# A change to a kernel

A Trainium2 kernel in raw Bass. Each change is traced through the code before it is run; then its result is given, and at the end why.

## The inputs

From the reference program:

~~~python
kernel_name = 'mk_adaln_d4_jaxref_r8_522ac5'
~~~

The reference program's inputs, by name, type and shape:

~~~text
L0_attn_x: float32 [16, 256, 128]
L0_attn_W_in: float32 [128, 512]
L0_attn_b_in: float32 [512]
L0_attn_conv_k: float32 [4, 1, 256]
L0_attn_conv_b: float32 [256]
L0_attn_A_log: float32 [256, 16]
L0_attn_W_xp: float32 [256, 48]
L0_attn_b_xp: float32 [48]
L0_attn_W_dt: float32 [16, 256]
L0_attn_b_dt: float32 [256]
L0_attn_D_ssm: float32 [256]
L0_attn_W_out: float32 [256, 128]
L0_attn_b_out: float32 [128]
L0_ffn_w_gate: float32 [352, 128]
L0_ffn_w_up: float32 [352, 128]
L0_ffn_w_down: float32 [128, 352]
L0_c: float32 [16, 128]
L0_wmod: float32 [128, 768]
L1_attn_Wq: float32 [128, 128]
L1_attn_bq: float32 [128]
L1_attn_Wk: float32 [128, 128]
L1_attn_bk: float32 [128]
L1_attn_Wv: float32 [128, 128]
L1_attn_bv: float32 [128]
L1_attn_Wo: float32 [128, 128]
L1_attn_bo: float32 [128]
L1_attn_lq1: float32 [16, 8]
L1_attn_lk1: float32 [16, 8]
L1_attn_lq2: float32 [16, 8]
L1_attn_lk2: float32 [16, 8]
L1_attn_gn_w: float32 [16, 8]
L1_attn_gn_b: float32 [16, 8]
L1_ffn_Wqkv: float32 [6, 128, 3072]
L1_ffn_q_scale: float32 [6, 64]
L1_ffn_k_scale: float32 [6, 64]
L1_ffn_Wo: float32 [6, 1024, 128]
L1_ffn_ln_g: float32 [6, 128]
L1_ffn_ln_b: float32 [6, 128]
L1_ffn_W1: float32 [6, 128, 682]
L1_ffn_b1: float32 [6, 682]
L1_ffn_W2: float32 [6, 341, 128]
L1_ffn_b2: float32 [6, 128]
L1_c: float32 [16, 128]
L1_wmod: float32 [128, 768]
L2_attn_Wq: float32 [128, 128]
L2_attn_bq: float32 [128]
L2_attn_Wk: float32 [128, 32]
L2_attn_bk: float32 [32]
L2_attn_Wv: float32 [128, 32]
L2_attn_bv: float32 [32]
L2_attn_Wo: float32 [128, 128]
L2_attn_bo: float32 [128]
L2_ffn_router_w: float32 [128, 8]
L2_ffn_router_b: float32 [8]
L2_ffn_routed_w1: float32 [8, 128, 64]
L2_ffn_routed_w3: float32 [8, 128, 64]
L2_ffn_routed_w2: float32 [8, 64, 128]
L2_ffn_shared_w1: float32 [2, 128, 64]
L2_ffn_shared_w3: float32 [2, 128, 64]
L2_ffn_shared_w2: float32 [2, 64, 128]
L2_c: float32 [16, 128]
L2_wmod: float32 [128, 768]
L3_attn_w_q: float32 [1024, 128]
L3_attn_w_k: float32 [1024, 128]
L3_attn_w_v: float32 [1024, 128]
L3_attn_w_o: float32 [128, 1024]
L3_ffn_w1: float32 [512, 128]
L3_ffn_b1: float32 [512]
L3_ffn_w2: float32 [128, 512]
L3_ffn_b2: float32 [128]
L3_c: float32 [16, 128]
L3_wmod: float32 [128, 768]
~~~

## The kernel

This version passes the check below. Parts that the changes do not touch are left out, as marked.

~~~python
import itertools
from contextlib import ExitStack
import numpy as np
import concourse.bass as bass
from concourse import mybir
P = 128
ALU = mybir.AluOpType
ACT = mybir.ActivationFunctionType
AX = mybir.AxisListType
F32 = mybir.dt.float32
BF16 = mybir.dt.bfloat16
I32 = mybir.dt.int32
# ... lines 13 to 33 left out
    core = Core()
    core.nc, core.ctx = nc, ctx
    core.B, core.S, core.D = x_in.shape
    def sb(name, shape, dt=F32):
        return ctx.enter_context(nc.sbuf_tensor(name, shape, dt))
    core.x = sb("x", [P, core.B, core.S])
    core.mod = sb("mod", [P, LAYERS, 6, core.B])
    core.ident = sb("ident", [P, P])
    core.mean_w = sb("mean_w", [P, P])
    core.center_w = sb("center_w", [P, P])
    core.eps = sb("eps", [P, 1])
    core.bf_raw = sb("bf_raw", [P, 2, 4, P])
    return core
def stage_load(core, T):
    nc, B, S = core.nc, core.B, core.S
    TT = B * S // P
    with ExitStack() as ctx:
        sg = Signals(nc, ctx, "ld")
# ... lines 52 to 85 left out
        def _(pool):
            pool.memset(core.ident[:, :], 0.0).then_inc(sg["zero"], 1)
# ... lines 88 to 90 left out
            pool.affine_select(out=core.ident[:, :], in_=core.ident[:, :], compare_op=ALU.not_equal, fill=1.0,
                               base=0, pattern=[[-1, P]], channel_multiplier=1).then_inc(sg["ident"], 1)
            pool.wait_ge(sg["ident"], 1)
            pool.wait_ge(sg["const"], 2)
            pool.tensor_tensor(core.center_w[:, :], core.ident[:, :], core.mean_w[:, :], ALU.subtract).then_inc(sg["const"], 1)
        @block.tensor
        def _(pe):
            pe.wait_ge(sg["ident"], 1)
            pe.wait_ge(sg["c_in"], 16 * LAYERS)
            pe.transpose(ps_c[:, :], c_rows[:, :], core.ident[0:LAYERS * B, 0:LAYERS * B]).then_inc(sg["c_turned"], 1)
# ... lines 101 to 115 left out
        def _(dve):
# ... lines 117 to 132 left out
            nc.vector.tensor_copy(graw[:, :, 1, :], mods[:, :, GATE_B, :]).then_inc(sg["gate"], 1)
            dve.wait_ge(sg["gate"], 1)
# ... lines 135 to 137 left out
            nc.vector.tensor_scalar(gsign[:, :, :, :], graw[:, :, :, :], 0.0, 2.0, ALU.is_ge, ALU.mult).then_inc(sg["gate"], 1)
            dve.wait_ge(sg["gate"], 2)
            nc.vector.tensor_scalar(gsign[:, :, :, :], gsign[:, :, :, :], -1.0, None, ALU.add).then_inc(sg["gate"], 1)
            dve.wait_ge(sg["gate"], 3)
# ... lines 142 to 144 left out
def stage_store(core, out):
    nc, B, S = core.nc, core.B, core.S
    TT = B * S // P
    groups = TT // 4
    with ExitStack() as ctx:
        sg = Signals(nc, ctx, "st")
# ... lines 151 to 175 left out
def wait(eng, sem, value):
    if not isinstance(value, int) or value > 0:
        eng.wait_ge(sem, value)
# ... lines 179 to 188 left out
class AdaNorm:
    def __init__(self, core, ctx, sg, layer, shift, scale, buffers=None):
        nc = core.nc
        self.core, self.sg, self.layer, self.shift, self.scale = core, sg, layer, shift, scale
        self.items = core.B // 2
        W = self.W = 2 * core.S
# ... lines 195 to 202 left out
    def pe(self, pe, between=lambda n: None):
        sg, core = self.sg, self.core
        for n in range(self.items + 1):
            between(n)
            if n < self.items:
                if n >= 4:
                    pe.wait_ge(sg["ln_normed"], n - 3)
                pe.matmul(self.cen[:, n % 4, :], core.center_w[:, :], self.x_item(n), start=True, stop=True).then_inc(sg["ln_centered"], 1)
            if n >= 1:
                m = n - 1
                if m >= 2:
                    pe.wait_ge(sg["ln_log"], m - 1)
                pe.wait_ge(sg["ln_square"], m + 1)
                pe.matmul(self.var[:, m % 2, :], core.mean_w[:, :], self.sq[:, m % 2, :], start=True, stop=True).then_inc(sg["ln_var"], 1)
    def act(self, act):
        nc, sg, core = self.core.nc, self.sg, self.core
        act.preload_act_table_set(LOG_EXP)
        for n in range(self.items + 1):
# ... lines 221 to 225 left out
            if n >= 1:
                m = n - 1
                act.wait_ge(sg["ln_var"], m + 1)
                if m >= 4:
                    act.wait_ge(sg["ln_normed"], m - 3)
# ... lines 231 to 233 left out
    def dve(self, dve, between=lambda n: None):
        nc, sg, core = self.core.nc, self.sg, self.core
        between(0)
        for m in range(self.items):
            between(m + 1)
            dve.wait_ge(sg["ln_rstd"], m + 1)
            h = self.h[:, 2 * m:2 * m + 2, :].rearrange("p b s -> p (b s)")
            nc.vector.tensor_tensor(h, self.cen[:, m % 4, :], self.rstd[:, m % 4, :], ALU.mult).then_inc(sg["ln_normed"], 1)
            dve.wait_ge(sg["ln_normed"], m + 1)
            for b in (2 * m, 2 * m + 1):
                last = nc.vector.tensor_scalar(self.h[:, b, :], self.h[:, b, :], core.mod[:, self.layer, self.scale, b:b + 1],
                                               core.mod[:, self.layer, self.shift, b:b + 1], ALU.mult, ALU.add)
            last.then_inc(sg["h"], 1)
def add_residual(core, sg, dve, n, tmp, b, layer, gate):
    xb = core.x[:, bass.ds(b, 1), :].rearrange("p b s -> p (b s)")
    return core.nc.vector.scalar_tensor_tensor(out=xb, in0=tmp, scalar=core.mod[:, layer, gate, bass.ds(b, 1)],
                                               in1=xb, op0=ALU.mult, op1=ALU.add)
# ... lines 251 to 255 left out
class SmallHeads:
    H, DH = 16, 8
    def __init__(self, core, ctx, sg, name, causal, v_cols):
        nc, S = core.nc, core.S
        self.core, self.sg, self.causal, self.v_cols = core, sg, causal, v_cols
        def sb(n, shape, dt=F32):
            return ctx.enter_context(nc.sbuf_tensor(f"{name}_{n}", shape, dt))
        def psum(n, shape, dt=F32):
            return ctx.enter_context(nc.psum_tensor(f"{name}_{n}", shape, dt))
# ... lines 265 to 284 left out
    def pool_consts(self, pool):
        sg, nc = self.sg, self.core.nc
# ... lines 287 to 292 left out
        pool.tensor_copy(self.identb[:, :], self.core.ident[:, :]).then_inc(sg["mask"], 1)
    def pe(self, pe, n, j):
        sg, H = self.sg, self.H
        def scores(h):
            g, r = h // 4, 32 * (h % 4)
            wait(pe, sg["exp"], H * n + h - 2)
            for qt in range(2):
                ks = self.keys(qt)
                last = pe.matmul(self.ps_s[:, h % 3, qt, 0:ks], self.q[r:r + 8, j, g, qt * P:(qt + 1) * P],
                                 self.k[r:r + 8, j, g, 0:ks], start=True, stop=not self.causal, tile_position=(r, 0))
                if self.causal:
                    last = pe.matmul(self.ps_s[:, h % 3, qt, ks - P:ks], self.identb[:, :], self.mask[:, :],
                                     start=False, stop=True)
            last.then_inc(sg["scores"], 1)
        def turn(h):
            pe.wait_ge(sg["exp"], H * n + h + 1)
            wait(pe, sg["probT"], H * n + h - 1)
            for qt, kt in self.blocks:
                last = pe.transpose(self.ps_t[:, h % 2, kt, qt * P:(qt + 1) * P],
                                    self.prob[:, h % 3, qt, kt * P:(kt + 1) * P], self.core.ident[:, :])
            last.then_inc(sg["turned"], 1)
        def values(h):
            pe.wait_ge(sg["probT"], H * n + h + 1)
            if h == 0:
                wait(pe, sg["heads_out"], n)
            for qt in range(2):
                kts = [kt for a, kt in self.blocks if a == qt]
                for kt in kts:
                    last = pe.matmul(self.ps_o[:, qt, h, :], self.probT[:, h % 2, kt, qt * P:(qt + 1) * P],
                                     self.v_of(j, kt, h), start=(kt == kts[0]), stop=(kt == kts[-1]))
            last.then_inc(sg["values"], 1)
        for s in range(H + 3):
            if s < H:
                scores(s)
            if 2 <= s < H + 2:
                turn(s - 2)
            if s >= 3:
                values(s - 3)
    def dve(self, dve, n, j):
        nc, sg, H = self.core.nc, self.sg, self.H
        def copy(h):
            dve.wait_ge(sg["turned"], H * n + h + 1)
            wait(dve, sg["values"], H * n + h - 1)
            if self.causal:
                nc.vector.tensor_copy(self.probT[:, h % 2, 0, :], self.ps_t[:, h % 2, 0, :])
                nc.vector.tensor_copy(self.probT[:, h % 2, 1, P:2 * P], self.ps_t[:, h % 2, 1, P:2 * P]).then_inc(sg["probT"], 1)
            else:
                nc.vector.tensor_copy(self.probT[:, h % 2, :, :], self.ps_t[:, h % 2, :, :]).then_inc(sg["probT"], 1)
        for s in range(H + 2):
            if s < H:
                dve.wait_ge(sg["scores"], H * n + s + 1)
                if s == 0:
                    wait(dve, sg["exp"], H * (n - 1))
                if self.causal:
                    for qt in range(2):
                        last = nc.vector.tensor_reduce(self.nmax[:, j, s, qt:qt + 1], self.ps_s[:, s % 3, qt, 0:self.keys(qt)],
                                                       AX.X, ALU.max, negate=True)
                else:
                    last = nc.vector.tensor_reduce(self.nmax[:, j, s, :], self.ps_s[:, s % 3, :, :], AX.X, ALU.max, negate=True)
                last.then_inc(sg["max"], 1)
            if s >= 2:
                copy(s - 2)
    def act(self, act, n, j):
        nc, sg, H = self.core.nc, self.sg, self.H
# ... lines 357 to 367 left out
        nc, sg, H = self.core.nc, self.sg, self.H
# ... lines 369 to 377 left out
def shape_constants(T):
    f32 = np.float32
    out = {}
    S, DH, H = T["L0_attn_x"].shape[1], 8, 16
# ... lines 382 to 409 left out
    E = T["L2_ffn_router_w"].shape[1]
# ... lines 411 to 472 left out
def stage_binary_ffn(core, T):
    nc, B, S = core.nc, core.B, core.S
    H = T["L3_ffn_w1"].shape[0]
    HT = H // P
    W = 2 * S
    with ExitStack() as ctx:
        sg = Signals(nc, ctx, "bf")
        def sb(name, shape, dt=F32):
            return ctx.enter_context(nc.sbuf_tensor("bf_" + name, shape, dt))
        def psum(name, shape, dt=F32):
            return ctx.enter_context(nc.psum_tensor("bf_" + name, shape, dt))
        ps_w = psum("ps_w", [P, 2, HT, P])
        ln = AdaNorm(core, ctx, sg, 3, SHIFT_B, SCALE_B)
# ... lines 486 to 495 left out
        items = B // 2
# ... lines 497 to 503 left out
        def _(pe):
# ... lines 505 to 513 left out
            pe.wait_ge(sg["ln_normed"], items)
            pe.wait_ge(sg["h"], items)
# ... lines 516 to 577 left out
        self.nc, self.sg, self.name = core.nc, sg, name
# ... lines 579 to 587 left out
        nc, sg, name = self.nc, self.sg, self.name
# ... lines 589 to 594 left out
        sg, name = self.sg, self.name
# ... lines 596 to 600 left out
        nc, sg, name, shape = self.nc, self.sg, self.name, [P, self.blocks, 16]
# ... lines 602 to 638 left out
def stage_fp4_ffn(core, T):
    nc, B, S = core.nc, core.B, core.S
    I = T["L0_ffn_w_gate"].shape[0]
# ... lines 642 to 645 left out
    with ExitStack() as ctx:
        sg = Signals(nc, ctx, "fp")
        def sb(name, shape, dt=F32):
            return ctx.enter_context(nc.sbuf_tensor("fp_" + name, shape, dt))
        def psum(name, shape, dt=F32):
            return ctx.enter_context(nc.psum_tensor("fp_" + name, shape, dt))
        ln = AdaNorm(core, ctx, sg, 0, SHIFT_B, SCALE_B)
# ... lines 653 to 662 left out
        gate = sb("gate", [P, 2, I])
# ... lines 664 to 693 left out
        def _(pool):
# ... lines 695 to 697 left out
            def first():
# ... lines 699 to 706 left out
        def _(pe):
# ... lines 708 to 713 left out
            def turn_weights():
                pe.wait_ge(sg["qw_done"], 1)
                m = 0
                for k in range(2):
                    for t in range(IT):
                        wait(pe, sg["wT"], m - 1)
                        src = wraw[:, (k * IT + t) * DB:(k * IT + t + 1) * DB, :].rearrange(flat)
                        pe.transpose((ps_t, ps_o)[m % 2][:, 0:P], src, core.ident[:, :]).then_inc(sg["w_turned"], 1)
                        m += 1
                for t in range(IT):
                    pe.wait_ge(sg["wT"], m - 1)
                    pe.transpose((ps_t, ps_o)[m % 2][0:rows[t], 0:P], down[:, t * P:t * P + rows[t]], core.ident[:, :]).then_inc(sg["w_turned"], 1)
                    m += 1
                pe.wait_ge(sg["wT"], m)
            def project(n):
# ... lines 729 to 739 left out
                last.then_inc(sg["up"], 1)
# ... lines 741 to 752 left out
            def first():
                ln.pe(pe)
                pe.wait_ge(sg["ln_normed"], B // 2)
# ... lines 756 to 769 left out
        def _(act):
            def fixed(n, j):
                wait(act, sg["h_turned"], n - 1)
                act.copy(h_fixed[:, j, :], ln.h[:, bass.ds(n, 1), :].rearrange("p b s -> p (b s)")).then_inc(sg["h_fixed"], 1)
            def tokens(n):
                act.wait_ge(sg["h_turned"], n + 1)
                wait(act, sg["qx_done"], n)
                act.copy(h_tok[:, :, :].rearrange(flat), ps_a[:, 0:S]).then_inc(sg["h_tok"], 1)
                qx.act(act, n, h_tok[:, :, :], sg["h_tok"])
            def weights():
                m = 0
                for k in range(2):
                    for t in range(IT):
                        act.wait_ge(sg["w_turned"], m + 1)
                        act.copy(wgu[:, k, t * P:t * P + rows[t]], (ps_t, ps_o)[m % 2][:, 0:rows[t]]).then_inc(sg["wT"], 1)
                        m += 1
                for t in range(IT):
                    act.wait_ge(sg["w_turned"], m + 1)
                    act.copy(wd[0:rows[t], t, :], (ps_t, ps_o)[m % 2][0:rows[t], 0:P]).then_inc(sg["wT"], 1)
                    m += 1
            def gates(n):
                act.wait_ge(sg["qx_taken"], n + 1)
                wait(act, sg["up"], n)
                act.copy(hqT[:, :, :].rearrange(flat), ps_b[:, 0:S]).then_inc(sg["hqT"], 1)
                act.wait_ge(sg["up"], n + 1)
                wait(act, sg["hid"], n)
                nc.scalar.activation(gate[:, :, :], ps_g[:, :, 0:I], ACT.Silu).then_inc(sg["silu"], 1)
            def hidden_turned(n, tiles=range(IT)):
                wait(act, sg["out"], n)
                for t in tiles:
                    act.wait_ge(sg["qh_taken"], IT * n + t + 1)
                    act.copy(hidT[0:rows[t], t, :], ps_t[0:rows[t], 0:S]).then_inc(sg["hidT"], 1)
            def first():
# ... lines 803 to 828 left out
        def _(dve):
# ... lines 830 to 832 left out
            def hidden(n):
                dve.wait_ge(sg["silu"], n + 1)
                wait(dve, sg["qh_sign"], n)
                nc.vector.tensor_tensor(hid[:, :, :], gate[:, :, :], ps_u[:, :, 0:I], ALU.mult).then_inc(sg["hid"], 1)
# ... lines 837 to 845 left out
            def first():
# ... lines 847 to 870 left out
def stage_gqa_attention(core, T):
    nc, B, S = core.nc, core.B, core.S
    H, DH, R, K, TOP = 16, 8, 4, 32, 16
    PAIRS, GROUPS = H // 2 * B, H // R * B
    ITEM = H // 2
    SLOTS = ITEM * (B + 4)
    with ExitStack() as ctx:
        sg = Signals(nc, ctx, "gq")
        def sb(name, shape, dt=F32):
            return ctx.enter_context(nc.sbuf_tensor("gq_" + name, shape, dt))
        def psum(name, shape, dt=F32):
            return ctx.enter_context(nc.psum_tensor("gq_" + name, shape, dt))
        ln = AdaNorm(core, ctx, sg, 2, SHIFT_A, SCALE_A)
# ... lines 884 to 911 left out
        LOADS = 9
        block = ctx.enter_context(nc.Block())
        @block.sync
        def _(sp):
# ... lines 916 to 921 left out
            sp.dma_start(bv[:, :], T["L2_attn_bv"].rearrange("(a n) -> a n", a=1).to_broadcast([P, 32])).then_inc(sg["w_in"], 16)
# ... lines 923 to 926 left out
        def _(pool):
# ... lines 928 to 935 left out
            pool.wait_ge(sg["w_in"], 16 * LOADS)
# ... lines 937 to 959 left out
        def _(pe):
            ln.pe(pe)
            pe.wait_ge(sg["ln_normed"], B // 2)
            pe.wait_ge(sg["h"], B // 2)
            pe.wait_ge(sg["w_in"], 16 * LOADS)
# ... lines 965 to 1032 left out
            def turn_out(G):
                pe.wait_ge(sg["o_sb"], G + 1)
                pe.wait_ge(sg["q_shifted"], min(G + 4, GROUPS))
# ... lines 1036 to 1049 left out
            for slot in range(SLOTS):
# ... lines 1051 to 1068 left out
                first, second = due(slot, 3, 1, PAIRS), due(slot, 8, 1, PAIRS)
# ... lines 1070 to 1077 left out
        def _(act):
            ln.act(act)
            act.wait_ge(sg["w_in"], 16 * LOADS)
# ... lines 1081 to 1096 left out
            def out_copy(G):
# ... lines 1098 to 1100 left out
                act.copy(o_sb[:, G % 2, :], ps_o[:, 0, :]).then_inc(sg["o_sb"], 1)
            def feat(n):
# ... lines 1103 to 1105 left out
                act.copy(o_feat[:, n % 2, :], ps_i[:, 0, :]).then_inc(sg["o_feat"], 1)
# ... lines 1107 to 1124 left out
        def _(dve):
            ln.dve(dve)
            dve.wait_ge(sg["w_in"], 16 * LOADS)
# ... lines 1128 to 1145 left out
            def maxima(p):
                G = p // 2
                dve.wait_ge(sg["scores"], 2 * (p + 1))
                if p % 2 == 0 and G >= 2:
                    dve.wait_ge(sg["max_turned"], G - 1)
                if p >= 1:
                    dve.wait_ge(sg["row_max"], 4 * p)
                for side in range(2):
                    c = 32 * (2 * (p % 2) + side) + TOP
                    for qt in range(2):
                        last = nc.vector.tensor_tensor_reduce(
                            out=masked[:, side, qt, P * (1 - qt):S], in0=ps_s[:, side, qt, 0:P * (qt + 1)], in1=mask[:, P * (1 - qt):S],
                            scale=1.0, scalar=-3e38, op0=ALU.add, op1=ALU.max,
                            accum_out=nmax[:, G % 2, qt, c:c + 1]).then_inc(sg["row_max"], 1)
# ... lines 1160 to 1193 left out
def stage_diff_attention(core, T):
    nc, B, S = core.nc, core.B, core.S
    H, DH, R, K = 16, 8, 4, 32
    PAIRS, GROUPS = H // 2 * B, H // R * B
    ITEM = H // 2
    SLOTS = ITEM * (B + 4)
    with ExitStack() as ctx:
        sg = Signals(nc, ctx, "df")
        def sb(name, shape, dt=F32):
            return ctx.enter_context(nc.sbuf_tensor("df_" + name, shape, dt))
        def psum(name, shape, dt=F32):
            return ctx.enter_context(nc.psum_tensor("df_" + name, shape, dt))
        ln = AdaNorm(core, ctx, sg, 1, SHIFT_A, SCALE_A)
# ... lines 1207 to 1236 left out
        LOADS = 8
        block = ctx.enter_context(nc.Block())
        @block.sync
        def _(sp):
# ... lines 1241 to 1244 left out
            sp.dma_start(bv[:, :], T["L1_attn_bv"].rearrange("(a n) -> a n", a=1).to_broadcast([P, P])).then_inc(sg["w_in"], 16)
# ... lines 1246 to 1255 left out
        def _(pe):
            ln.pe(pe)
            pe.wait_ge(sg["ln_normed"], B // 2)
            pe.wait_ge(sg["h"], B // 2)
            pe.wait_ge(sg["w_in"], 16 * LOADS)
# ... lines 1261 to 1320 left out
            def turn_out(G):
                pe.wait_ge(sg["o_sb"], G + 1)
                pe.wait_ge(sg["q_shifted"], min(G + 4, GROUPS))
# ... lines 1324 to 1344 left out
            for slot in range(SLOTS):
# ... lines 1346 to 1352 left out
                if (G := due(slot, 11, 2, GROUPS)) is not None:
                    weigh(G)
                if (G := due(slot, 13, 2, GROUPS)) is not None:
# ... lines 1356 to 1364 left out
                first, second = due(slot, 3, 1, PAIRS), due(slot, 8, 1, PAIRS)
                for half in range(2):
                    for side in range(2):
                        if first is not None:
                            scores(first, side, half)
# ... lines 1370 to 1373 left out
        def _(act):
# ... lines 1375 to 1377 left out
            act.wait_ge(sg["w_in"], 16 * LOADS)
# ... lines 1379 to 1396 left out
            def out_copy(G):
# ... lines 1398 to 1400 left out
                act.copy(o_sb[:, G % 2, :], ps_o[:, 0, :]).then_inc(sg["o_sb"], 1)
# ... lines 1402 to 1420 left out
            for slot in range(SLOTS):
# ... lines 1422 to 1424 left out
                if (G := due(slot, 12, 2, GROUPS)) is not None:
# ... lines 1426 to 1437 left out
        def _(dve):
            dve.wait_ge(sg["w_in"], 16 * LOADS)
# ... lines 1440 to 1468 left out
            def maxima(p):
                G = p // 2
                dve.wait_ge(sg["scores"], 2 * (p + 1))
                if p % 2 == 0 and G >= 2:
                    dve.wait_ge(sg["max_turned"], G - 1)
                for side in range(2):
                    last = nc.vector.tensor_reduce(nmax[:, G % 2, :, 32 * (2 * (p % 2) + side) + DH], ps_s[:, side, :, :], AX.X,
                                                   ALU.max, negate=True)
                last.then_inc(sg["max"], 1)
# ... lines 1478 to 1481 left out
            def normalise(G):
# ... lines 1483 to 1489 left out
                for t in range(2):
                    last = nc.vector.tensor_tensor(o_tok[:, n % 2, t, 32 * g:32 * g + 32].rearrange("p (r d) -> p r d", r=R),
                                                   turned[:, t, :, 0:DH],
                                                   recip[:, G % 2, t, :].rearrange("p (r a) -> p r a", a=1).to_broadcast([P, R, DH]), ALU.mult)
# ... lines 1494 to 1510 left out
            for slot in range(SLOTS):
# ... lines 1512 to 1516 left out
                if (G := due(slot, 6, 2, GROUPS)) is not None:
                    shift(G)
                if (G := due(slot, 13, 2, GROUPS)) is not None:
# ... lines 1520 to 1526 left out
                if (p := due(slot, 3, 1, PAIRS)) is not None:
                    maxima(p)
def stage_causal_attention(core, T):
    nc, B, S = core.nc, core.B, core.S
    OT = T["L3_attn_w_q"].shape[0] // P
    INV = float(OT * P) ** -0.5
    with ExitStack() as ctx:
        sg = Signals(nc, ctx, "ca")
        def sb(name, shape, dt=F32):
            return ctx.enter_context(nc.sbuf_tensor("ca_" + name, shape, dt))
        def psum(name, shape, dt=F32):
            return ctx.enter_context(nc.psum_tensor("ca_" + name, shape, dt))
        ln = AdaNorm(core, ctx, sg, 3, SHIFT_A, SCALE_A)
# ... lines 1540 to 1589 left out
        def _(pe):
# ... lines 1591 to 1596 left out
            pe.wait_ge(sg["ln_normed"], B // 2)
# ... lines 1598 to 1602 left out
            def scores(n, j):
                pe.wait_ge(sg["q"], n + 1)
                for t in range(2):
                    last = pe.transpose(ps_m[:, j, 0, t * P:(t + 1) * P], h_fixed[:, j, t * P:(t + 1) * P], core.ident[:, :])
# ... lines 1607 to 1611 left out
            def turn(n, j):
                pe.wait_ge(sg["normed"], n + 1)
                wait(pe, sg["probT"], n - 1)
                for m in range(3):
                    last = pe.transpose(ps_t[:, j, m, :], prob[:, j, m, :], core.ident[:, :])
# ... lines 1617 to 1640 left out
        def _(act):
            ln.act(act)
            def queries(n, j):
                act.wait_ge(sg["queries"], n + 1)
                wait(act, sg["scores"], n - 1)
                act.copy(q[:, j, :], ps_m[:, j, 1, :]).then_inc(sg["q"], 1)
            def tokens(n, j):
                act.wait_ge(sg["h_turned"], n + 1)
                wait(act, sg["mixed"], n - 1)
                act.copy(h_tok[:, j, :, :].rearrange("p a b -> p (a b)"), ps_m[:, j, 0, :]).then_inc(sg["h_tok"], 1)
# ... lines 1651 to 1655 left out
            def turned(n, j):
                act.wait_ge(sg["turned"], n + 1)
                wait(act, sg["mixed"], n - 1)
                act.copy(probT[:, j, :, :], ps_t[:, j, 0:3, :]).then_inc(sg["probT"], 1)
            def mixed(n, j):
                act.wait_ge(sg["mixed"], n + 1)
                wait(act, sg["out"], n - 1)
                act.copy(mix[:, j, :], ps_c[:, j, 0, :]).then_inc(sg["mix"], 1)
# ... lines 1664 to 1676 left out
        def _(dve):
# ... lines 1678 to 1682 left out
            def maxima(n, j):
                dve.wait_ge(sg["scores"], n + 1)
                wait(dve, sg["turned"], n - 1)
                nc.vector.scalar_tensor_tensor(out=prob[:, j, :, :].rearrange("p a b -> p (a b)"),
                                               in0=ps_s[:, j, 0:3, :].rearrange("p a b -> p (a b)"), scalar=INV,
                                               in1=mask[:, :, :].rearrange("p a b -> p (a b)"), op0=ALU.mult,
                                               op1=ALU.add).then_inc(sg["masked"], 1)
                dve.wait_ge(sg["masked"], n + 1)
                wait(dve, sg["exp"], n - 1)
                nc.vector.tensor_reduce(nmax[:, j, 0:1], prob[:, j, 0, :], AX.X, ALU.max, negate=True)
                nc.vector.tensor_reduce(nmax[:, j, 1:2], prob[:, j, 1:3, :].rearrange("p a b -> p (a b)"), AX.X, ALU.max,
                                        negate=True).then_inc(sg["max"], 1)
# ... lines 1695 to 1705 left out
            def step(k, j):
                if live(k - SCORE):
                    maxima(k - SCORE, 1 - j)
# ... lines 1709 to 1713 left out
def stage_local_transformer(core, T):
    nc, B, S = core.nc, core.B, core.S
# ... lines 1716 to 1723 left out
    with ExitStack() as ctx:
        sg = Signals(nc, ctx, "lt")
        def sb(name, shape, dt=F32):
            return ctx.enter_context(nc.sbuf_tensor("lt_" + name, shape, dt))
        def psum(name, shape, dt=F32):
            return ctx.enter_context(nc.psum_tensor("lt_" + name, shape, dt))
        z = sb("z", [P, 2, WINDOWS, 8, WIN])
        parts = z[:, :, :, :, :].rearrange("p a w i q -> p (a w i q)").rearrange("p (k w) -> p k w", k=8)
        ln = AdaNorm(core, ctx, sg, 1, SHIFT_B, SCALE_B, [parts[:, 0:2, :], parts[:, 2:6, :]])
# ... lines 1733 to 1770 left out
        ps = psum("ps", [P, 4, 2 * 512])
        X0, X1, X2, X3 = (ps[:, i, :] for i in range(4))
# ... lines 1773 to 1803 left out
        def _(sp):
# ... lines 1805 to 1816 left out
            def front_weights(l):
# ... lines 1818 to 1820 left out
                sp.dma_start(scales[:, :, :, :].rearrange("p a b d -> p (a b d)"),
                             T["L1_scales"][one, :].to_broadcast([P, 4 * DH])).then_inc(sg["front_in"], 16)
# ... lines 1823 to 1881 left out
        def _(pool):
# ... lines 1883 to 1890 left out
            def ident_at(r):
                return core.ident[r:r + WIN, r:r + WIN].rearrange("p (w i) -> p w i", w=1)
            for r in range(0, P, WIN):
                first, last = (0, 1) if r % 64 else (1, 4)
                pool.tensor_copy(place[r:r + WIN, WIN * first:WIN * last].rearrange("p (w i) -> p w i", i=WIN),
                                 ident_at(r).to_broadcast([WIN, last - first, WIN])).then_inc(sg["zeros"], 1)
            pool.wait_ge(sg["zeros"], 10)
            for t in range(2):
                pool.tensor_copy(mask[:, t, :, :], maskf[:, t, :, :].to_broadcast([P, H // 2, 2 * WIN])).then_inc(sg["zeros"], 1)
# ... lines 1900 to 1904 left out
            def unit_length(m, u):
                pool.wait_ge(sg["added"], 4 * m.n + u + 1)
                pool.wait_ge(sg["rnorm"], 4 * m.n + u + 1)
                pool.tensor_tensor(qk[:, u, :, :], qk[:, u, :, :], rnorm[:, u, :, :].to_broadcast([P, H, DH]),
                                   ALU.mult).then_inc(sg["qk"], 1)
            def normalize(m, t):
                pool.wait_ge(sg["recip"], 2 * m.n + t + 1)
                pool.tensor_tensor(prob[:, t, :, :], prob[:, t, :, :], total[:, t, :, :].to_broadcast([P, H, 2 * WIN]),
# ... lines 1913 to 1928 left out
        def _(pe):
# ... lines 1930 to 1933 left out
            pe.wait_ge(sg["ln_normed"], B // 2)
# ... lines 1935 to 1947 left out
            def turn_qk(m, u, to):
                pe.wait_ge(sg["qk"], 4 * m.n + u + 1)
                for g in range(H // 2):
                    last = pe.transpose(to[:, P * g:P * g + P], qk[:, u, 2 * g:2 * g + 2, :].rearrange("p a b -> p (a b)"), core.ident[:, :])
# ... lines 1952 to 1967 left out
            def turn_x(m, to):
                for i, w in enumerate(EARLY):
                    last = pe.transpose(to[:, P * i:P * i + P], xs[:, m.j, WIN * w:WIN * w + P], core.ident[:, :])
                last.then_inc(sg["x_turned"], 1)
            def turn_p(m, t, to):
                pe.wait_ge(sg["prob"], 2 * m.n + t + 1)
                for i in range(H // 2):
                    last = pe.transpose(to[:, P * i:P * i + P], prob[:, t, 2 * i:2 * i + 2, :].rearrange("p a c -> p (a c)"), core.ident[:, :])
                last.then_inc(sg["p_turned"], 1)
            def weigh(m, i, to):
                t, pair = i // 2, i % 2
                for w in (2 * pair, 2 * pair + 1):
                    for k in range(2):
                        r, c = 64 * k, 512 * k + 256 * (w % 2)
                        copy, i_w = window(4 * t + w, k)
                        last = pe.matmul(to[:, c:c + 256], xw[r:r + 64, copy, i_w, :],
# ... lines 1984 to 1999 left out
            def up(n, k, to):
                for t in range(FT):
                    c = FF * (1 - k) + P * t
                    last = pe.matmul(to[0:frows[t], S * t:S * t + S], w_1[:, c:c + frows[t]], xn[:, :], start=True, stop=True)
                last.then_inc(sg["f_up"], 1)
# ... lines 2005 to 2009 left out
            def body(back, front, layer_ends=False):
# ... lines 2011 to 2057 left out
                if n:
# ... lines 2059 to 2062 left out
                    up(n, 0, X3)
# ... lines 2064 to 2067 left out
                if n:
                    up(n, 1, X1)
# ... lines 2070 to 2101 left out
        def _(act):
# ... lines 2103 to 2120 left out
            def turned_qk(m, u, src):
# ... lines 2122 to 2125 left out
                act.copy(dst, src.rearrange("p (g s) -> p g s", s=P)).then_inc(sg["qkT"], 1)
# ... lines 2127 to 2129 left out
            def turned_p(m, t, src):
                act.wait_ge(sg["p_turned"], 2 * m.n + t + 1)
                act.wait_ge(sg["z_made"], 8 * m.n + 4 * t - 4)
                act.copy(probT[:, t, :, :].rearrange("p i q -> p (i q)"), src).then_inc(sg["pT"], 1)
            def turned_x(m):
# ... lines 2135 to 2137 left out
                act.copy(xw[:, 0, :, :].rearrange("p w d -> p (w d)"), X3[:, 0:4 * P]).then_inc(sg["xw"], 1)
            def weighed(n, i, src):
# ... lines 2140 to 2142 left out
                act.copy(dst, src.rearrange("p (k c) -> p k c", k=2)).then_inc(sg["z"], 1)
# ... lines 2144 to 2203 left out
            def next_layer(l, back, front):
                body(back, front)
                for k in range(2):
                    act.wait_ge(sg["fold_made"], 2 * (l + 1))
                    act.copy(fold[:, k, :, :].rearrange("p g n -> p (g n)"), (X1, X3)[k]).then_inc(sg["folded"], 1)
# ... lines 2209 to 2213 left out
        def _(dve):
# ... lines 2215 to 2220 left out
            def rotate(m, u):
# ... lines 2222 to 2226 left out
                nc.vector.tensor_tensor(qk[:, u, :, :], src, table[:, t, a, 0, :, :].to_broadcast([P, H, DH]), ALU.mult)
                dve.wait_ge(sg["added"], 4 * m.n + u - 1)
                for k in range(2):
                    last = nc.vector.tensor_tensor(rot[:, u % 2, :, HD * k:HD * k + HD], src[:, :, HD * (1 - k):HD * (1 - k) + HD],
                                                   table[:, t, a, 1, :, HD * k:HD * k + HD].to_broadcast([P, H, HD]), ALU.mult)
# ... lines 2232 to 2236 left out
            def softmax(m, t, src):
# ... lines 2238 to 2242 left out
                nc.vector.tensor_tensor(prob[:, t, :, :], s, nmax[:, t, :, :].to_broadcast([P, H, 2 * WIN]), ALU.subtract).then_inc(sg["s_read"], 1)
# ... lines 2244 to 2333 left out
def stage_mamba(core, T):
    nc, B, S = core.nc, core.B, core.S
    C2 = T["L0_attn_conv_b"].shape[0]
    CT = C2 // P
    R = T["L0_attn_W_dt"].shape[0]
# ... lines 2339 to 2344 left out
    with ExitStack() as ctx:
        sg = Signals(nc, ctx, "mb")
        def sb(name, shape, dt=F32):
            return ctx.enter_context(nc.sbuf_tensor("mb_" + name, shape, dt))
        def psum(name, shape, dt=F32):
            return ctx.enter_context(nc.psum_tensor("mb_" + name, shape, dt))
        ln = AdaNorm(core, ctx, sg, 0, SHIFT_A, SCALE_A)
        w_in = sb("w_in", [P, 4, P])
# ... lines 2353 to 2386 left out
        LOADS = 19
# ... lines 2388 to 2391 left out
        def run(eng, ahead, here, phase, back, early):
            def item(n, j, more=True, early_too=True):
                first = isinstance(n, int) and n == 0
                for g in range(G):
# ... lines 2396 to 2400 left out
                    if not first:
# ... lines 2402 to 2419 left out
        def _(sp):
# ... lines 2421 to 2443 left out
            def phase(n, j, g):
                if g == 4:
# ... lines 2446 to 2454 left out
                    for name, low, high in (("b_soon", 0, SOON), ("b_late", SOON, N)):
                        sp.dma_start(bs[:, j, 0, low:high, :].rearrange("p n s -> p (n s)"),
                                     rows[j:j + 1, S * low:S * high].to_broadcast([P, S * (high - low)])).then_inc(sg[name], 16)
            run(sp, idle, idle, phase, idle, idle)
        @block.gpsimd
        def _(pool):
# ... lines 2461 to 2464 left out
            pool.wait_ge(sg["w_in"], 16 * LOADS)
            for t in range(CT):
                for k in range(TAPS):
                    pool.tensor_tensor(taps[:, k, t, :], core.ident[:, :], kern[:, k, t:t + 1].to_broadcast([P, P]), ALU.mult)
                last = pool.tensor_tensor(skip[:, t, :], core.ident[:, :], cols[:, 2, t:t + 1].to_broadcast([P, P]), ALU.mult)
            last.then_inc(sg["diagonals"], 1)
            pool.tensor_copy(sel[:, :], staged).then_inc(sg["sel"], 1)
            def ahead(n, j, g):
# ... lines 2473 to 2477 left out
                pool.tensor_tensor(drive[:, g % 2, :, :, :], u[:, j, :, :, :].to_broadcast([P, CT, 2, S]),
                                   bs[:, j, :, 2 * g:2 * g + 2, :].to_broadcast([P, CT, 2, S]), ALU.mult).then_inc(sg["drive"], 1)
# ... lines 2480 to 2510 left out
        def _(pe):
            ln.pe(pe)
            pe.wait_ge(sg["ln_normed"], B // 2)
            pe.wait_ge(sg["h"], B // 2)
            pe.wait_ge(sg["w_in"], 16 * LOADS)
# ... lines 2516 to 2524 left out
            def summed(n, j, g):
# ... lines 2526 to 2528 left out
                for k in range(2):
                    last = pe.matmul(ps_y[:, :], core.ident[:, :], read[:, g % 2, :, k, :], start=(g == 0 and k == 0),
# ... lines 2531 to 2591 left out
        def _(act):
            ln.act(act)
            act.wait_ge(sg["w_in"], 16 * LOADS)
# ... lines 2595 to 2655 left out
        def _(dve):
            ln.dve(dve)
            dve.wait_ge(sg["ln_normed"], B // 2)
            nc.vector.memset(decay[:, :, :, :, :], 0.0).then_inc(sg["first_zero"], 1)
            dve.wait_ge(sg["w_in"], 16 * LOADS)
            dve.wait_ge(sg["A_exp"], 1)
            nc.vector.tensor_scalar(A[:, :, :], A[:, :, :], -1.0, None, ALU.mult).then_inc(sg["A"], 1)
            def here(n, j, g):
# ... lines 2664 to 2673 left out
                nc.vector.tensor_tensor(read[:, g % 2, :, :, :], state[:, g % 2, :, :, :],
                                        ps_n[:, :, :, :].to_broadcast([P, CT, 2, S]), ALU.mult).then_inc(sg["read"], 1)
# ... lines 2676 to 2688 left out
def stage_moe(core, T):
    nc, B, S = core.nc, core.B, core.S
    E = T["L2_ffn_router_w"].shape[1]
    PAIRS = E // 2 + 1
    GATED = PAIRS - 1
    W = 2 * S
    GROUPS = 4
    with ExitStack() as ctx:
        sg = Signals(nc, ctx, "mo")
        def sb(name, shape, dt=F32):
# ... lines 2699 to 2704 stand in the diff
        TT = EACH * W // P
        wr = sb("wr", [P, E])
        br = sb("br", [P, 1, E])
        rank = sb("rank", [P, 1, E])
        w13 = sb("w13", [P, 2, PAIRS, P])
        w2 = sb("w2", [P, PAIRS, P])
        gatesT = sb("gatesT", [E, items, W])
        gate_b = sb("gate_b", [P, 3, GATED, W])
        rows = nc.dram_tensor("mo_rows", [items, E * W], F32).ap()
        logit = sb("logit", [P, GROUPS, TT, E])
        rest = sb("rest", [P, GROUPS, TT, E])
        cand = sb("cand", [P, GROUPS, TT, E])
        best = sb("best", [P, GROUPS, 2, TT, E])
        top = sb("top", [P, GROUPS, 2, TT, 1])
        ctop = sb("ctop", [P, GROUPS, TT, 1])
        gate = sb("gate", [P, GROUPS, TT, E])
# ... lines 2721 to 2731 stand in the diff
            item = (q + 3) // PAIRS
            return (item, item + 1) if (q + 3) % PAIRS == 0 and item % EACH == 0 and EACH <= item < items else ()
# ... lines 2734 to 2742 stand in the diff
                sp.wait_ge(sg["gateT"], i + 1)
                sp.dma_start(rows[i:i + 1, :].rearrange("a (x w) -> (a x) w", x=E), gatesT[:, i, :]).then_inc(sg["rows"], 16)
                sp.wait_ge(sg["rows"], 16 * (i + 1))
                if i >= 3:
                    sp.wait_ge(sg["hid"], GATED * (i - 2))
                for k in range(2):
                    sp.dma_start(gate_b[64 * k:64 * k + 64, i % 3, :, :].rearrange("p e w -> p (e w)"),
# ... lines 2750 to 2775 stand in the diff
                if q >= 2:
                    pe.wait_ge(sg["ungated"], q - 1)
                for k in range(2):
                    last = pe.matmul(ps_h[:, q % 2, k, :], w13[:, k, weights(q), :], ln.h[:, 2 * i:2 * i + 2, :].rearrange("p b s -> p (b s)"),
                                     start=True, stop=True)
                last.then_inc(sg["up"], 1)
            def down(q):
                i, e = divmod(q, PAIRS)
                if e == 0:
                    pe.wait_ge(sg["ungated"], q + 1)
                    if i >= 2:
                        pe.wait_ge(sg["added"], i - 1)
# ... lines 2788 to 2801 stand in the diff
                if q + 2 < STEPS:
                    up(q + 2)
                down(q)
        @block.scalar
        def _(act):
            ln.act(act)
            def exps(g):
                act.wait_ge(sg["shifted"], g + 1)
# ... lines 2810 to 2816 stand in the diff
                    act.wait_ge(sg["ungated"], q - 1)
                nc.scalar.activation(act1[:, q % 2, :], ps_h[:, q % 2, 0, :], ACT.Silu).then_inc(sg["silu"], 1)
            exps(0)
            for i in range(EACH):
                turned(i)
            for g in range(1, GROUPS):
                exps(g)
            act.preload_act_table_set(SILU)
            silu(0)
            silu(1)
            for q in range(STEPS):
                for i in turns(q):
                    turned(i)
                if q + 2 < STEPS:
# ... lines 2831 to 2841 stand in the diff
                dve.wait_ge(sg["top"], g + 1)
                nc.vector.tensor_tensor(gate[:, g, :, :], logit[:, g, :, :], top[:, g, 0, :, :].to_broadcast([P, TT, E]),
                                        ALU.subtract).then_inc(sg["shifted"], 1)
            def choose(g):
                steps = 14
                made = 0
                def done(ins):
                    nonlocal made
                    made += 1
                    ins.then_inc(sg["route"], 1)
                    return steps * g + made
                def after(value):
                    dve.wait_ge(sg["route"], value)
                for k, src in enumerate((logit, rest)):
                    if k == 1:
                        after(done(nc.vector.tensor_reduce(top[:, g, 1, :, 0], src[:, g, :, :], AX.X, ALU.max)))
                        yield
                    after(done(nc.vector.tensor_tensor(cand[:, g, :, :], src[:, g, :, :], top[:, g, k, :, :].to_broadcast([P, TT, E]), ALU.is_equal)))
                    yield
                    after(done(nc.vector.tensor_tensor(cand[:, g, :, :], cand[:, g, :, :], rank[:, :, :].to_broadcast([P, TT, E]), ALU.mult)))
                    yield
                    after(done(nc.vector.tensor_reduce(ctop[:, g, :, 0], cand[:, g, :, :], AX.X, ALU.max)))
                    yield
                    after(done(nc.vector.tensor_tensor(best[:, g, k, :, :], cand[:, g, :, :], ctop[:, g, :, :].to_broadcast([P, TT, E]), ALU.is_equal)))
                    yield
                    if k == 0:
                        after(done(nc.vector.scalar_tensor_tensor(out=rest[:, g, :, :].rearrange("p t e -> p (t e)"),
                                                                  in0=best[:, g, 0, :, :].rearrange("p t e -> p (t e)"), scalar=-1e30,
                                                                  in1=logit[:, g, :, :].rearrange("p t e -> p (t e)"), op0=ALU.mult, op1=ALU.add)))
                        yield
                after(done(nc.vector.tensor_tensor(best[:, g, 0, :, :], best[:, g, 0, :, :], best[:, g, 1, :, :], ALU.add)))
                yield
                dve.wait_ge(sg["route_exp"], g + 1)
                after(done(nc.vector.tensor_tensor(gate[:, g, :, :], gate[:, g, :, :], best[:, g, 0, :, :], ALU.mult)))
                yield
                after(done(nc.vector.tensor_reduce(gsum[:, g, :, 0], gate[:, g, :, :], AX.X, ALU.add)))
                yield
                after(done(nc.vector.reciprocal(gsum[:, g, :, :], gsum[:, g, :, :])))
                yield
                nc.vector.tensor_tensor(gate[:, g, :, :], gate[:, g, :, :], gsum[:, g, :, :].to_broadcast([P, TT, E]), ALU.mult).then_inc(sg["gate"], 1)
            def residual(i):
                dve.wait_ge(sg["down"], PAIRS * (i + 1))
                for k in range(2):
                    last = add_residual(core, sg, dve, i, ps_d[:, i % 2, k * S:(k + 1) * S], 2 * i + k, 2, GATE_B)
                last.then_inc(sg["added"], 1)
            def hidden(q):
                i, e = divmod(q, PAIRS)
                dve.wait_ge(sg["silu"], q + 1)
                if q >= 3:
                    dve.wait_ge(sg["down"], q - 2)
                nc.vector.tensor_tensor(hid[:, q % 3, :], act1[:, q % 2, :], ps_h[:, q % 2, 1, :], ALU.mult).then_inc(sg["ungated"], 1)
                if e > 0:
# ... lines 2894 to 2901 stand in the diff
            choices = itertools.chain(*(choose(g) for g in range(1, GROUPS)))
            for q in range(STEPS):
                hidden(q)
                if q % PAIRS == 1 and q > PAIRS:
                    residual(q // PAIRS - 1)
                for _ in range(3):
                    next(choices, None)
            residual(items - 1)
STAGES = (stage_mamba, stage_fp4_ffn, stage_diff_attention, stage_local_transformer,
# ... lines 2911 to 2913 left out
        core = open_core(nc, ctx, T["L0_attn_x"])
# ... lines 2915 to 2918 left out
def kernel(**inputs):
# ... lines 2920 to 2922 left out
    arrays, T = {}, {}
    given = {name: np.ascontiguousarray(a) for name, a in inputs.items()}
    for name, a in {**given, **shape_constants(given)}.items():
        arrays[f"in_{name}"] = a
        T[name] = nc.dram_tensor(f"in_{name}", a.shape, mybir.dt.from_np(a.dtype), kind="ExternalInput").ap()
# ... lines 2928 to 2932 left out
~~~

## The check

Each version is built for the chip and then run in the instruction-level simulator with its race detector on. The run must end, and the outputs must be finite and agree with the reference within bounds. A version can fail by a data race, a semaphore race, a deadlock, NaN or inf, wrong values, a read of memory that it has not written, or a refusal by the build. The simulator fills memory that was never written with NaN and refuses most reads of bytes that still belong to an earlier tile. The race detector takes semaphore waits and drains, with what follows from them, as order. Queue order serves between TensorE's matmuls and transposes, except in the row-tile case below; on another engine it does not order a compute instruction's write after an earlier compute instruction's read, whatever the distance. It also counts as data races, when nothing orders them, two engines on one PSUM bank and 32-partition quadrant, reads included; two matmuls from different row tiles of one tiling mode into one bank and quadrant; and two Pool instructions in which different Q7 cores both read or both write the same 16 partitions, the cores being counted from each operand's start partition. A wait on an engine's compute instruction covers its earlier compute instructions. Most reads of SBUF or PSUM bytes last written under another tensor's name are refused, padding included.

## Change 1, to the kernel above

~~~diff
--- before.py
+++ after.py
@@ -2699,6 +2699,7 @@
             return ctx.enter_context(nc.sbuf_tensor("mo_" + name, shape, dt))
         def psum(name, shape, dt=F32):
             return ctx.enter_context(nc.psum_tensor("mo_" + name, shape, dt))
+        ps_r = psum("ps_r", [P, 2, W])
         ln = AdaNorm(core, ctx, sg, 2, SHIFT_B, SCALE_B)
         items = B // 2
         EACH = items // GROUPS
@@ -2721,11 +2722,12 @@
         gsum = sb("gsum", [P, GROUPS, TT, 1])
         act1 = sb("act1", [P, 2, W])
         hid = sb("hid", [P, 3, W])
-        ps_r = psum("ps_r", [P, 2, W])
         ps_d = psum("ps_d", [P, 2, W])
         ps_h = psum("ps_h", [P, 2, 2, W])
         STEPS = PAIRS * items
-        LOADS = 5
+        ROUTER_LOADS, LOADS = 3, 2
+        def logits_of(g):
+            return ps_r[:, 0, g * TT * E:(g + 1) * TT * E]
         def weights(q):
             return (q % PAIRS - 1) % PAIRS
         def turns(q):
@@ -2734,9 +2736,9 @@
         block = ctx.enter_context(nc.Block())
         @block.sync
         def _(sp):
-            sp.dma_start(wr[:, :], T["L2_ffn_router_w"]).then_inc(sg["w_in"], 16)
-            sp.dma_start(br[:, 0, :], T["L2_ffn_router_b"].rearrange("(a n) -> a n", a=1).to_broadcast([P, E])).then_inc(sg["w_in"], 16)
-            sp.dma_start(rank[:, 0, :], T["moe_rank"]).then_inc(sg["w_in"], 16)
+            sp.dma_start(wr[:, :], T["L2_ffn_router_w"]).then_inc(sg["router_in"], 16)
+            sp.dma_start(br[:, 0, :], T["L2_ffn_router_b"].rearrange("(a n) -> a n", a=1).to_broadcast([P, E])).then_inc(sg["router_in"], 16)
+            sp.dma_start(rank[:, 0, :], T["moe_rank"]).then_inc(sg["router_in"], 16)
             sp.dma_start(w13[:, :, :, :], T["L2_w13"]).then_inc(sg["w_in"], 16)
             sp.dma_start(w2[:, :, :], T["L2_w2"]).then_inc(sg["w_in"], 16)
             for i in range(items):
@@ -2750,26 +2752,19 @@
                                  rows[i:i + 1, k * GATED * W:(k + 1) * GATED * W].to_broadcast([64, GATED * W])).then_inc(sg[f"gates{i % 3}"], 16)
         @block.tensor
         def _(pe):
-            ln.pe(pe)
-            pe.wait_ge(sg["ln_normed"], items)
-            pe.wait_ge(sg["w_in"], 16 * LOADS)
-            pe.wait_ge(sg["h"], items)
             def logits(g):
-                if g >= 2:
-                    pe.wait_ge(sg["logit_read"], g - 1)
-                    pe.wait_ge(sg["gateT"], g - 1)
+                pe.wait_ge(sg["router_in"], 16 * ROUTER_LOADS)
+                pe.wait_ge(sg["h"], EACH * (g + 1))
                 for t in range(TT):
                     c = g * TT + t
-                    last = pe.matmul(ps_r[:, g % 2, t * E:(t + 1) * E], ln.h[:, c // 2, P * (c % 2):P * (c % 2) + P], wr[:, :],
+                    last = pe.matmul(logits_of(g)[:, t * E:(t + 1) * E], ln.h[:, c // 2, P * (c % 2):P * (c % 2) + P], wr[:, :],
                                      start=True, stop=True)
                 last.then_inc(sg["logits"], 1)
             def turn(i):
                 pe.wait_ge(sg["gate"], i // EACH + 1)
-                pe.wait_ge(sg["logit_read"], 2 if i < EACH else GROUPS)
-                if i >= 2:
-                    pe.wait_ge(sg["gateT"], i - 1)
+                wait(pe, sg["gateT"], i)
                 for t in range(W // P):
-                    last = pe.transpose(ps_r[0:E, i % 2, t * P:(t + 1) * P], gate[:, i // EACH, (i % EACH) * (W // P) + t, :], core.ident[:, :])
+                    last = pe.transpose(ps_r[0:E, 1, t * P:(t + 1) * P], gate[:, i // EACH, (i % EACH) * (W // P) + t, :], core.ident[:, :])
                 last.then_inc(sg["gate_turned"], 1)
             def up(q):
                 i = q // PAIRS
@@ -2788,14 +2783,18 @@
                 else:
                     pe.wait_ge(sg["hid"], GATED * i + e)
                 pe.matmul(ps_d[:, i % 2, :], w2[:, weights(q), :], hid[:, q % 3, :], start=(e == 0), stop=(e == PAIRS - 1)).then_inc(sg["down"], 1)
-            logits(0)
-            logits(1)
+            def first_logits(n):
+                if n == items - 2:
+                    logits(0)
+            ln.pe(pe, first_logits)
+            for g in range(1, GROUPS):
+                logits(g)
+            pe.wait_ge(sg["ln_normed"], items)
+            pe.wait_ge(sg["w_in"], 16 * LOADS)
+            up(0)
+            up(1)
             for i in range(EACH):
                 turn(i)
-            logits(2)
-            logits(3)
-            up(0)
-            up(1)
             for q in range(STEPS):
                 for i in turns(q):
                     turn(i)
@@ -2810,7 +2809,7 @@
                 nc.scalar.activation(gate[:, g, :, :], gate[:, g, :, :], ACT.Exp).then_inc(sg["route_exp"], 1)
             def turned(i):
                 act.wait_ge(sg["gate_turned"], i + 1)
-                act.copy(gatesT[:, i, :], ps_r[0:E, i % 2, :]).then_inc(sg["gateT"], 1)
+                act.copy(gatesT[:, i, :], ps_r[0:E, 1, :]).then_inc(sg["gateT"], 1)
             def silu(q):
                 act.wait_ge(sg["up"], q + 1)
                 if q >= 2:
@@ -2831,11 +2830,10 @@
                     silu(q + 2)
         @block.vector
         def _(dve):
-            ln.dve(dve)
-            dve.wait_ge(sg["w_in"], 16 * LOADS)
             def maxima(g):
                 dve.wait_ge(sg["logits"], g + 1)
-                ps = ps_r[:, g % 2, 0:TT * E].rearrange("p (t e) -> p t e", e=E)
+                dve.wait_ge(sg["router_in"], 16 * ROUTER_LOADS)
+                ps = logits_of(g).rearrange("p (t e) -> p t e", e=E)
                 nc.vector.tensor_tensor(logit[:, g, :, :], ps, br[:, :, :].to_broadcast([P, TT, E]), ALU.add).then_inc(sg["logit_read"], 1)
                 dve.wait_ge(sg["logit_read"], g + 1)
                 nc.vector.tensor_reduce(top[:, g, 0, :, 0], logit[:, g, :, :], AX.X, ALU.max).then_inc(sg["top"], 1)
@@ -2894,8 +2892,15 @@
                     dve.wait_ge(sg["ungated"], q + 1)
                     dve.wait_ge(sg[f"gates{i % 3}"], 32 * (i // 3 + 1))
                     nc.vector.tensor_tensor(hid[:, q % 3, :], hid[:, q % 3, :], gate_b[:, i % 3, weights(q), :], ALU.mult).then_inc(sg["hid"], 1)
-            maxima(0)
-            for _ in choose(0):
+            first = choose(0)
+            def first_choices(n):
+                if n == items - 2:
+                    maxima(0)
+                if n > items - 2:
+                    for _ in range(4):
+                        next(first)
+            ln.dve(dve, first_choices)
+            for _ in first:
                 pass
             for g in range(1, GROUPS):
                 maxima(g)
~~~

### Trace

1. The diff, hunk by hunk.
 - `ps_r` is allocated before `AdaNorm`, ahead of `ps_d` and `ps_h`.
 - `LOADS = 5` becomes `ROUTER_LOADS, LOADS = 3, 2`. `logits_of(g)` places all four groups' logits in `ps_r[:, 0, ...]`.
 - The loads of `wr`, `br` and `rank` increment a new semaphore `router_in`. `w13` and `w2` stay on `w_in`.
 - PE: `logits(g)` waits on `router_in` and `h`, and its `logit_read`/`gateT` waits go. `turn` uses plane 1 only, waits `gateT >= i`, and drops its `logit_read` wait.
 - PE order: `logits(0)` runs inside `ln.pe` at `n == items - 2`, then `logits(1..3)`, the `ln_normed` and `w_in` waits, `up(0)`, `up(1)`, the turns.
 - ACT: `turned` reads plane 1.
 - DVE: `maxima` reads `logits_of(g)` and waits on `router_in`. The `w_in` wait goes.
 - DVE order: `maxima(0)` and eight steps of `choose(0)` run inside `ln.dve`.

2. PSUM placement. `qt*P` over two tiles covers S elsewhere, so S = 256 and W = 512, and one W plane in fp32 is 2 KiB, one bank. `ps_r`, `ps_d` and `ps_h` take 2 + 2 + 4 = 8 banks. `AdaNorm` indexes `cen` with `n % 4` and `var` with `m % 2`, which makes 6 banks. The earlier code could only fit if `AdaNorm` gives its PSUM back; the lines that do so are left out. With `ps_r` held first, 2 + 6 = 8 fits, and `ps_r` no longer lies over `cen` or `var`. That is what lets logits run during the norm. `ps_d` and `ps_h` may lie over the norm's banks, and `up(0)` still follows `pe.wait_ge(sg["ln_normed"], items)`, which comes after the last `cen` read and, through `ln_rstd`, the last `var` read. No trouble here.

3. Loads. Does any reader miss its data? `wr` is read in `logits` after `router_in >= 48`; `br` and `rank` are read by DVE from `maxima(0)` on, after its own `router_in >= 48`. Three DMAs give exactly 48, so a partial count cannot satisfy the wait. `w_in` now reaches 32 = 16 * 2, which PE awaits before `up(0)`; `w2` is read later on the same queue. All readers are covered.

4. Could the interleaving deadlock? Take items = 8, EACH = 2. PE at n = 6 has issued centring 0..5 and variance 0..4, then `logits(0)` needs `h >= 2`. DVE calls `between(m + 1)`, so n = 6 comes before m = 5, with h = 5 already reachable. `maxima(0)` waits `logits >= 1`, which PE can give. At n = 7 and n = 8 four steps each make 8 of `choose(0)`. The `route_exp` wait lies after the eleventh yield, so it runs after `ln.dve`, when ACT can finish `ln.act` and reach `exps(0)`. In general h reaches items - 3, and EACH <= 4*EACH - 3. There is no cycle. `made` still ends at 14 per group, so the `route` values hold.

5. Plane 1. `turn(i)` writes bank 1 after `gateT >= i`, so the ACT copy of item i - 1 has finished; `turned(i)` reads after `gate_turned >= i + 1`. Logits no longer use that bank, so the lost `logit_read` wait matters nothing there. For i = 0 the helper `wait` emits nothing, and nothing earlier used the bank within this stage. Ordered.

6. Bank 0. The groups have disjoint columns: group g takes `g*TT*E:(g+1)*TT*E`. With E = 8 and B = 16, TT is 8 and `4*TT*E` is 256, which fits 512. Disjoint columns prevent overwriting, but is one bank shared by two engines at once? PE writes with `pe.matmul(logits_of(g)[...], ...)`, 128 tokens as output rows, so all four quadrants. DVE reads all 128 partitions with `nc.vector.tensor_tensor(logit[:, g, :, :], ps, br..., ALU.add)`. The Trainium skill's PSUM page says that a TensorE write and a VectorE read in one bank and quadrant collide even at disjoint columns, without arbitration. An order is therefore needed between each `logits(g + 1)` and the read in `maxima(g)`.

7. Search for that order, items = 8, EACH = 2. `maxima(0)` reads bank 0 after `logits >= 1` and before DVE's m = 5, so the first increments that follow the read are `logit_read` = 1, `top` = 1, `shifted` = 1 and later `ln_normed` = 6, h = 6. What does PE wait for before `logits(1)`? At n = 6 it is `ln_normed >= 3`, at n = 7 `ln_normed >= 4`. The variance matmuls await `ln_log` and `ln_square` from ACT. ACT's printed wait is `ln_normed >= m - 3`, at most 4. Then `logits(1)` waits `h >= 4`. All of these are met by DVE work done before the read in `maxima(0)`. The removed `logit_read` wait was the one that followed a read, and nothing printed replaces it. For larger EACH the gap is the same: `h >= 2*EACH` is below items - 2.

8. Later groups. `logits(2)` awaits `h >= 6`, which follows `maxima(0)`, but not `maxima(1)`. `maxima(1)` runs after `ln.dve` and the rest of `choose(0)`, waiting only for `logits >= 2`. `logits(2)` and `logits(3)` wait at most for `h >= 8`, given before `maxima(1)`. So `logits(2)` may write bank 0 while DVE reads group 1, and `logits(3)` likewise beside the reads of groups 1 and 2. This does not depend on hidden ACT lines: h = items precedes `maxima(1)` on DVE, and PE needs nothing more from DVE until `turn`, which comes after all four `logits`.

9. Are values harmed otherwise? Each logits matmul has `start=True, stop=True`, and clearing bits leaves the data of other columns alone, as the skill's PSUM page says. The numbers would be right if the accesses did not meet. The fault is the unordered sharing.

10. Weighing. Loads, bank 1, the generator split and the slot reuse over the norm's banks close. Bank 0 stays open: PE writes for groups 1 to 3 are unordered with DVE reads of earlier groups in the same bank and quadrants, and the detector counts that whatever the timing. A column overflow of the bank is ruled out. The forecast is a data race in the form of a PSUM bank conflict.

Verdict before the run: it fails with a data race (chance of passing: 5 in 100).

### Result

The version failed with a data race.

~~~text
PsumBankConflict: PSUM bank conflict (core 0): PE WRITE(mo_ps_r) and the earlier DVE READ(mo_ps_r) both use PSUM bank 0, partitions 0-31, and nothing orders them: the earlier instruction is DVE instruction #6081 and engine PE is only synchronized with DVE instructions through #6077.
Prior Instruction I-30573 : DVE TensorTensor wait:S[mo_router_in]>=48 out=[dt.float32@mo_logit_set:[[256, 128], [1, 64]]] in=[dt.float32@mo_ps_r_set:[[1024, 128], [1, 64]], dt.float32@mo_br_set:[[8, 128], [0, 8], [1, 8]]] op=AluOpType.add  update:S[mo_logit_read]++1
Current Instruction I-30059 :  PE Matmult wait:S[mo_h]>=4 out=[dt.float32@mo_ps_r_set+64:[[1024, 128], [1, 8]]] in=[dt.float32@mo_wr_set:[[8, 128], [1, 8]], dt.float32@h23_set+1024:[[4096, 128], [1, 128]]] start_tensor_calc=True stop_tensor_calc=True tile_size=(128, 128) tile_position=(0, 0) 
~~~

## Trying a fix

Step 7 found it: DVE #6081 is `maxima(0)` reading `ps_r` columns 0-63; the PE write at `+64` is `logits(1)`. Its `mo_h>=4` covers DVE only through #6077. Each `logits(g)` with g >= 1 needs `logit_read >= g`, which also cures step 8's groups.

~~~diff
--- before.py
+++ after.py
@@ -2756,4 +2756,5 @@
                 pe.wait_ge(sg["router_in"], 16 * ROUTER_LOADS)
                 pe.wait_ge(sg["h"], EACH * (g + 1))
+                wait(pe, sg["logit_read"], g)
                 for t in range(TT):
                     c = g * TT + t
~~~

Every later group now writes bank 0 only after DVE has read all earlier groups. The risk is a cycle: `logits(2)` waits for `maxima(1)`, which follows `choose(0)` and `exps(0)`, but none of these needs `up` or `turn`, so none appears. Each `logit_read` increment not yet counted follows the `logits` group that PE issues after its wait. The four groups end at column 256 of 512. A fault hidden by the first remains possible. Chance of passing: 91 in 100.

The patched version passed the check.

The run confirms that `wait(pe, sg["logit_read"], g)` clears the bank conflict and that the new wait closes no cycle; the patched version was not run on a chip. It cures the fault for groups 1 to 3. It gives up an overlap: `logits(2)` now waits for `maxima(1)`, after `choose(0)`, and `logits(3)` for `maxima(2)`. `up(0)` and `up(1)`, behind them in PE's order, wait as well.

## Why change 1 failed

The Trainium skill's PSUM page supplies the deciding rule: TensorE and VectorE may not use one bank and quadrant at once, even at disjoint columns. Change 1 put all groups' logits into plane 0 and took away two things that protected these lines: the alternating `g % 2` planes and the `logit_read` wait.

A chip is exposed too: that page reports `PSUM_COLLISION`, and mostly wrong data for the reader, if the accesses overlap in time.

The trace in hindsight. Steps 6 and 7 decided it, and they hold. The message bears out step 6's count: its `[1, 64]` per group makes four groups fill 256 of the 512 columns, so there is no overflow. It also bears out the values that step 7 took, items = 8 and EACH = 2.

Step 8's later races are not in the message, which names a single conflict. The patched version orders those groups too, because its wait counts up with `g`.

Step 2 rested on left-out lines for how `AdaNorm`'s banks are released.

To carry over. When a change packs several groups' results into one PSUM bank, check that every matmul into that bank and every read of it by another engine, where they touch the same 32-partition quadrant, are ordered one way or the other, even at disjoint columns.
